# A change to a kernel

A Trainium2 kernel in raw Bass. Each change is traced through the code before it is run; then its result is given, and at the end why.

## The inputs

The reference program's inputs, by name, type and shape:

~~~text
x: float32 [4096, 256]
adj: int32 [4096, 4096]
L0_gnn_W_self: float32 [256, 256]
L0_gnn_b_self: float32 [256]
L0_gnn_W_nb: float32 [256, 256]
L0_gnn_b_nb: float32 [256]
L0_gnn_W_comb: float32 [512, 256]
L0_gnn_b_comb: float32 [256]
L0_ffn_Wg: float32 [256, 8]
L0_ffn_bg: float32 [8]
L0_ffn_W1: float32 [8, 256, 256]
L0_ffn_b1: float32 [8, 256]
L0_ffn_W2: float32 [8, 256, 256]
L0_ffn_b2: float32 [8, 256]
~~~

## The kernel

This version passes the check below. Parts that the changes do not touch are left out, as marked.

~~~python
import math
from contextlib import ExitStack
import concourse.bass as bass
from concourse import mybir
ALU = mybir.AluOpType
ACT = mybir.ActivationFunctionType
AX = mybir.AxisListType
F32 = mybir.dt.float32
F16 = mybir.dt.float16
F8 = mybir.dt.float8e4
BF16 = mybir.dt.bfloat16
I32 = mybir.dt.int32
U32 = mybir.dt.uint32
P = 128
Q = 32
G = P // Q
EPS = 1e-5
XS = 2.0 ** 11
def gnn_moe_kernel(nc, x, adj, W_self, b_self, W_nb, b_nb, W_comb, b_comb, Wg, bg, W1, b1, W2, b2, out):
    N, D = x.shape
    E, _, H = W1.shape
    NT = N // P
    B = 4
    NG = NT // B
    KT = D // P
    NQ = N // G
    TT = 2 * P
# ... lines 28 to 35 left out
    SEG = NG // 2 + 1
    RUNS = SEG * E
    def done_by(k):
        return (2 * B * P * (max(k, NG // 2 - 1) + 1) + E * (TT - 1)) // TT
# ... lines 40 to 42 left out
    x_v = x.rearrange("(g k c e) d -> g k c (e d)", g=G, k=NG, c=Q, e=B)
    out_v = out.rearrange("(g k c e) d -> g k c (e d)", g=G, k=NG, c=Q, e=B)
    adj_q = adj.rearrange("n (g j) -> (n g) j", g=G)
    adj_v = adj.rearrange("(b k r e) (g j) -> k e g r b j", b=G, k=NG, r=Q, e=B, g=G)
    yp_v = yp_dram[0:2 * N, :].rearrange("(k p e) d -> k p (e d)", k=NG, p=P, e=2 * B)
    with ExitStack() as ctx:
        def sb(name, shape, dt):
            return ctx.enter_context(nc.sbuf_tensor(name, shape, dt))
        def sem(name):
            return ctx.enter_context(nc.semaphore(name))
        bank = [ctx.enter_context(nc.psum_tensor(f"bank{i}", [P, 512], F32)) for i in range(8)]
# ... lines 54 to 60 left out
        cbank = bank[1]
# ... lines 62 to 73 left out
        stage = sb("stage", [P, 4, 2, NQ], I32)
        mask = sb("mask", [P, 2, G, NQ], F8)
# ... lines 76 to 79 left out
        wg_f = sb("wg_f", [P, KT, E], F32)
# ... lines 81 to 83 left out
        bcol = sb("bcol", [P, 2, KT], F32)
# ... lines 85 to 88 left out
        ones = sb("ones", [P, P], F16)
        iota8 = sb("iota8", [P, E], F32)
        region = sb("region", [P, 1, E + 1], F32)
        carry = sb("carry", [P, NG], F32)
# ... lines 93 to 110 left out
        m100 = sb("m100", [P, 1], F32)
# ... lines 112 to 163 left out
        wraw = cut_setup(4 * KT * D).rearrange("p (w t n) -> p w t n", w=4, t=KT)
# ... lines 165 to 170 left out
        bbig = cut_setup(2 * KT * P).rearrange("p (w t n) -> p w t n", w=2, t=KT)
        ZR = 8
        zT = cut_setup(ZR * 2 * KT * P).bitcast(F16).rearrange("p (r h q n) -> p r h q n", r=ZR, h=2, q=2 * KT)
        b2_bc = z_flat[:, :].bitcast(F32)[:, 0:E * H].rearrange("p (e n) -> p e n", e=E)
        ring = stage[:, :, :, :].rearrange("p a b c -> p (a b c)").bitcast(F32)
# ... lines 176 to 203 left out
        passed = cut_late(2 * RUNS).rearrange("p (a r) -> p a r", a=2)
        col = cut_late(2)
        runi = cut_late(EB).bitcast(I32)
        diag = cut_late(EB).bitcast(F16).rearrange("p (a t) -> p a t", a=2)
        tabps = fold[0][:, 0:2 * EB]
        etp16 = [b_[:, :].bitcast(F16) for b_ in tps]
# ... lines 210 to 216 stand in the diff
        s_wtp, s_wtc, s_fold, s_wfh, s_scw = (sem(n) for n in (
            "weights_transposed", "wT_copied", "weights_folded", "fold_hi", "fold_scales"))
        s_gi = sem("gather_indices")
        s_fmx, s_fmr, s_fch, s_wf, s_bb, s_cp, s_cb = (sem(n) for n in (
            "fold_max", "fold_max_sums", "fold_chain", "fold_split", "bias_spread", "const_product", "const_row"))
        s_st, s_ve, s_rs, s_nb = sem("stats_chain"), sem("variance"), sem("rstd"), sem("norm_scales")
        s_xhA, s_xhP, s_ztp, s_zth, s_ztl = (sem(n) for n in (
            "normalised_by_scalar", "normalised_by_pool", "z_transposed", "zT_hi", "zT_lo"))
# ... lines 225 to 231 stand in the diff
            "normalised2", "hi2", "lo2", "transposed2", "transposed2_copied", "logits_product"))
        s_lg = sem("logits")
        s_rc, s_both, s_sl, s_rkp, s_slot = (sem(n) for n in ("route_chain", "one_hots", "slot_chain", "ranks", "slots"))
        s_sc = [sem("first_half_dispatched"), sem("second_half_dispatched")]
        s_ew, s_emx, s_emr, s_ech, s_es, s_eh, s_el = (sem(n) for n in (
            "expert_weights_loaded", "expert_max", "expert_max_sums", "expert_chain", "expert_scales",
            "expert_hi", "expert_lo"))
        s_tch, s_tab, s_dum = (sem(n) for n in ("table_chain", "tables", "dummies_written"))
        s_padw, s_gap, s_pow, s_eb = sem("pads_written"), sem("logit_gaps"), sem("gap_powers"), sem("power_base")
        s_er = [sem(f"expert_rows_loaded{i}") for i in range(R)]
        s_etp, s_idc, s_exT, s_ehp, s_eg, s_ehi, s_elo, s_eyp, s_ey = (sem(n) for n in (
            "e_transposed", "e_numbers_copied", "e_transposed_copied", "e_hidden_product", "e_hidden", "e_hidden_hi", "e_hidden_lo",
            "e_out_product", "e_out"))
        s_ysc = [sem(f"outputs_scattered{i}") for i in range(RY)]
        s_padr, s_yh, s_tdg, s_tps = sem("pad_places"), sem("last_half_of_pairs_loaded"), sem("table_columns"), sem("table_spread")
        s_g2, s_gt = sem("gate_steps"), sem("outputs_weighted")
        s_yl, s_o1, s_o2, s_out = [sem(f"pairs_loaded{i}") for i in range(Y)], sem("first_added"), sem("second_added"), sem("out_written")
# ... lines 249 to 261 left out
        def div(t, u, known, lag, n):
            return (known - lag) // n if known is not None else (unroll[0] // n) * kreg[0] + (u - lag) // n
# ... lines 264 to 275 left out
        def live(known, lag, total=None):
            total = NT if total is None else total
            return known is None or 0 <= known - lag < total
# ... lines 279 to 281 left out
                          pad[:, :, :].to_broadcast((P, 2, RW))).then_inc(s_padw, 16)
        OWN, PAIRS, AHEAD = 2 * B, NT // 2, 5
        UNIT = 2.0 ** -19
        def z_row(t):
            return z_hi[:, at(t), 0:D].rearrange("p o d -> p (o d)")
        def pair(ps):
# ... lines 288 to 295 stand in the diff
            for lag in lags:
                if live(known, lag, ET):
                    held[lag] = kept.get(u - lag)
                    if held[lag] is None:
                        held[lag] = eng.value_load(tab[0:1, 1, at(t - lag)], min_val=0, max_val=E - 1)
                    kept[u - lag] = held[lag]
            held["tiles"] = {j: r for j, r in kept.items() if j > u - max(lags)}
        XCUT = (0, 1, 2, 4, 6, NG)
        def load_x(eng, i, quadrants):
            a, b = XCUT[i:i + 2]
            for g in quadrants:
                eng.dma_start(x_sb[Q * g:Q * g + Q, B * a:B * b, :].rearrange("p (k e) d -> p k (e d)", e=B),
                              x_v[g, a:b].rearrange("k c n -> c k n")).then_inc(s_x[i], 16)
        def write_half(eng, h):
            eng.wait_ge(s_o2, NG + h)
            t = NT - B + h * B // 2
            for g in range(G):
                eng.dma_start(out_v[g, NG - 1, :, h * B // 2 * D:(h + 1) * B // 2 * D],
                              x_sb[Q * g:Q * g + Q, t:t + B // 2, :].rearrange("p e d -> p (e d)")).then_inc(s_out, 16)
        def apart(eng):
            eng.nop(nofuse=True)
        block = ctx.enter_context(nc.Block())
        @block.sync
# ... lines 319 to 335 stand in the diff
            def load_expert(k):
                if k:
                    sp.wait_ge(s_el, 2 * k)
                for w, m in enumerate((W1, W2)):
                    sp.dma_start(wst[:, w], m[k].rearrange("(t p) n -> p t n", p=P)).then_inc(s_ew, 16)
            def write_dummy(i):
                q = E * CAP + i * TT
                sp.dma_start(xs_dram[q:q + TT, :].rearrange("(p s) n -> p s n", s=2),
                             pad[:, :, :].to_broadcast((P, 2, RW))).then_inc(s_dum, 16)
            for t in range(NT):
                load_adj(t)
                if t == 0:
                    sp.dma_start(const_bc[:, :], b_comb.rearrange("(o n) -> o n", o=1).to_broadcast((P, D))).then_inc(s_bc, 16)
                    sp.dma_start(bg_bc[:, :], bg.rearrange("(o n) -> o n", o=1).to_broadcast((P, E))).then_inc(s_bc, 16)
# ... lines 350 to 356 stand in the diff
                write_dummy(i)
            def load_rows(t):
                if t == 0:
                    sp.wait_ge(s_sc[0], 16 * NT)
                if t == EA:
                    sp.wait_ge(s_dum, 16 * DUM)
                    sp.wait_ge(s_padw, 16 * E)
                    sp.wait_ge(s_tab, 4)
                    sp.wait_ge(s_sc[1], 16 * NT)
                if t == R:
                    sp.wait_ge(s_padr, 1)
                    for e in range(E):
                        write_pad(sp, e)
                a = t % R
                if t >= R:
                    sp.wait_ge(s_etp, t - R + 1)
                    sp.wait_ge(s_idc, t - R + 1)
                    apart(sp)
                row = sp.value_load(tab[0:1, 0, at(t)], min_val=0, max_val=ROWS - TT)
                sp.dma_start(erow_f[:, a], xs_dram[bass.ds(row, TT), :].rearrange("(p s) n -> p s n", s=2)).then_inc(s_er[a], 16)
                if t == R - 1:
                    sp.wait_ge(s_mm, NT)
                    sp.dma_start(b2_bc[:, :, :].rearrange("p e n -> p (e n)"),
                                 b2.rearrange("(o e) n -> o (e n)", o=1).to_broadcast((P, E * H))).then_inc(s_b2, 16)
            def load_pairs(k):
                if k == 0 or done_by(k) > done_by(k - 1):
                    for a in range(RY):
                        sp.wait_ge(s_ysc[a], 32 * -(-(done_by(k) - a) // RY))
                if k >= Y:
                    sp.wait_ge(s_o2, k - Y + 1)
                if k < NG - 1:
                    sp.dma_start(yin[k % Y].rearrange("p e k n -> p (e k n)"), yp_v[k]).then_inc(s_yl[k % Y], 16)
                else:
                    for h in range(2):
                        sp.dma_start(yin[k % Y][:, h * B // 2:(h + 1) * B // 2].rearrange("p e k n -> p (e k n)"),
                                     yp_v[k, :, h * B * D:(h + 1) * B * D]).then_inc((s_yl[k % Y], s_yh)[h], 16)
            def write_out(k):
                sp.wait_ge(s_o2, k + 1)
                for g in range(G):
                    sp.dma_start(out_v[g, k], x_sb[Q * g:Q * g + Q, B * k:B * k + B, :].rearrange("p e d -> p (e d)")).then_inc(s_out, 16)
# ... lines 397 to 400 left out
            for k in range(Y, NG):
# ... lines 402 to 404 left out
            write_out(NG - 2)
            write_half(sp, 0)
            sp.wait_ge(s_out, 16 * G * (NG + 1))
        @block.gpsimd
        def _(pool):
# ... lines 410 to 419 left out
            gp.iota(row32[:, :, TOK:TOK + 1], [[2 * B * P, NG], [2, B], [0, 1]], base=0, channel_multiplier=2 * B).then_inc(s_io, 1)
# ... lines 421 to 430 left out
            def rstd(k):
# ... lines 432 to 434 left out
                gp.tensor_tensor(nbx[:, at(B * k, B)], mean[:, at(B * k, B)], rs[:, at(B * k, B)], ALU.mult).then_inc(s_nb, 1)
            def gather(t):
                s = 2 * (t % 2) + 1
                if t >= 2:
                    pool.wait_ge(s_mA, t - 1)
                for b in (2, 3):
                    gp.indirect_dma_start(
                        out=stage[:, s, b - 2, :], out_offset=None, in_=adj_q[:, :],
                        in_offset=bass.IndirectOffsetOnAxis(ap=gidx[:, 0:1], axis=0),
                        element_offset=(b * NQ + t // B * P + t % B) * N).then_inc(s_adj[s], 16)
# ... lines 445 to 457 left out
            def normalise(t):
                gp.tensor_scalar(x_row(t), flat(x_sb, t), rs[:, at(t)], nbx[:, at(t)], ALU.mult, ALU.add).then_inc(s_xhP, 1)
# ... lines 460 to 464 left out
                                 const_bc[:, :].rearrange("p (o d) -> p o d", o=1).to_broadcast((P, B, D)), ALU.add).then_inc(s_sfc, 1)
            for k in range(NG):
                rstd(k)
                if k == 1:
                    gather(0)
                if k >= OWN // B:
# ... lines 471 to 490 stand in the diff
            for s in range(GATE_STEPS + 1):
                if s > HOT and s % B == (HOT + 1) % B and (s - HOT) // B < NG - 1:
                    powers_of_e((s - HOT) // B)
                if s == LAST_POWERS:
                    powers_of_e(NG - 1)
                if 0 <= s - X1 < NT:
                    t = s - X1
                    pool.wait_ge(s_ve2, t + 1)
# ... lines 499 to 507 stand in the diff
            def scatter(t):
                a = t % RY
                pool.wait_ge(s_idc, t + 1)
                pool.wait_ge(s_gt, t + 1)
                for s in range(2):
# ... lines 513 to 518 left out
        def _(act):
            sc = nc.scalar
            act.dma_start(wraw[:, 2:4].rearrange("p w t n -> p (w t) n"),
                          W_comb.rearrange("(t p) n -> p t n", p=P)).then_inc(s_w, 16)
            for i in range(len(XCUT) - 1):
                load_x(act, i, (2, 3))
            act.wait_ge(s_cst, 1)
            sc.activation(unused[:, :], m100[:, :], ACT.Sigmoid)
            def masks(t, u, known):
                s = 2 * (u % 2) + 1
                act.wait_ge(s_adj[s], 32 * (div(t, u, known, 0, 2) + 1))
                if known is None or known >= 2:
                    act.wait_ge(s_T, t - 1)
# ... lines 532 to 537 stand in the diff
                    sc.activation(x_row(t), flat(x_sb, t), ACT.Identity, bias=nbx[:, at(t)], scale=rs[:, at(t)]).then_inc(s_xhA, 1)
            def zt_hi(i):
                act.wait_ge(s_ztp, i + 1)
                if i >= ZR:
                    act.wait_ge(s_sp, i - ZR + 1)
                sc.copy(zT[:, i % ZR, 0].rearrange("p q n -> p (q n)"), zps[i % 3][:, :]).then_inc(s_zth, 1)
            for w in range(2):
                act.wait_ge(s_wtp, w + 1)
                sc.copy(wT[:, w].rearrange("p t n -> p (t n)"), wps[w][:, :]).then_inc(s_wtc, 1)
            for k in range(OWN // B):
                normalise(k)
            for i in range(AHEAD - 1):
                zt_hi(i)
            act.wait_ge(s_scw, 2)
            for w in range(KT):
                sc.activation(wf[:, 0, w, :], fold[w][:, :], ACT.Copy, scale=scw[:, 0:1]).then_inc(s_wfh, 1)
            zt_hi(AHEAD - 1)
            for i in range(PAIRS):
                act.wait_ge(s_up, i + 1)
                sc.activation(z_hi[:, at(2 * i, 2), 0:D], pair(ups[i % 2]), ACT.Copy, scale=UNIT).then_inc(s_uh, 1)
                act.wait_ge(s_sp, i + 1)
                sc.activation(rows_f[:, at(2 * i, 2), 0:D], pair(sps[i % 2]), ACT.Copy, scale=scw[:, 2:3]).then_inc(s_self, 1)
                if i + AHEAD < PAIRS:
                    zt_hi(i + AHEAD)
                if i in MASKS:
                    t = MASKS.index(i)
                    masks(t, t, t)
            def main_step(t, u, known):
                if live(known, LOGIT):
                    act.wait_ge(s_tp2, t - LOGIT + 1)
                    if known is None or known - LOGIT >= 1:
                        act.wait_ge(s_lgp, t - LOGIT)
                    apart(act)
                    sc.copy(xT[:, :], tp2[:, :]).then_inc(s_xT2, 1)
                if live(known, NORM):
# ... lines 573 to 580 stand in the diff
                act.wait_ge(s_es, k + 1)
                for w in range(2):
                    sc.activation(w12[:, at(k), w, 0].rearrange("p o t n -> p (o t n)"), wst[:, w].rearrange("p t n -> p (t n)"),
                                  ACT.Copy, scale=s12[:, w:w + 1]).then_inc(s_eh, 1)
            steps(act, main_step, 3, NT + LOGIT, tail=1)
            sc.activation(unused[:, :], m100[:, :], ACT.Gelu)
            def gate_rows(j):
# ... lines 588 to 590 left out
                apart(act)
                for s in range(2):
                    last = sc.activation(ysb[:, a, s, :], ysb[:, a, s, :], ACT.Copy, scale=gate[:, a, s:s + 1])
                last.then_inc(s_gt, 1)
            def expert_step(t, u, known):
# ... lines 596 to 600 left out
                for h in range(KT):
                    act.wait_ge(s_ehp, 2 * t + h + 1)
                    sc.activation(ehid[:, u % 2, h, :], hps[2 * (u % 2) + h][:, 0:TT], ACT.Gelu,
                                  bias=b1c[:, bass.ds(ex, 1), h], scale=sc1[:, bass.ds(ex, 1)]).then_inc(s_eg, 1)
# ... lines 605 to 607 left out
                sc.activation(ehl[:, u % 2, 0].rearrange("p t n -> p (t n)"), ehid[:, u % 2].rearrange("p t n -> p (t n)"),
                              ACT.Copy, scale=shs[:, bass.ds(ex, 1)]).then_inc(s_ehi, 1)
# ... lines 610 to 613 left out
            act.wait_ge(s_b12, 16)
# ... lines 615 to 619 left out
        def _(dve):
            v = nc.vector
            def stats_a(k):
# ... lines 623 to 625 left out
                for e in range(B):
                    if e == 0:
                        apart(dve)
                    v.bn_aggr(mv[:, e, :], st6[:, e, :]).then_inc(s_st, 1)
                dve.wait_ge(s_st, 2 * B * (k + 1))
                v.tensor_scalar(mean[:, at(B * k, B)], mv[:, :, 0], -1.0, None, ALU.mult)
                v.tensor_scalar(ve[:, at(B * k, B)], mv[:, :, 1],
                                EPS, XS ** -2, ALU.add, ALU.mult).then_inc(s_ve, 1)
# ... lines 634 to 638 left out
            v.tensor_scalar(identf[:, :], diff[:, :], 0.0, None, ALU.is_equal).then_inc(s_idt, 1)
            v.tensor_scalar(ident[:, :], diff[:, :], 0.0, None, ALU.is_equal).then_inc(s_idt, 1)
            v.tensor_scalar(upper[:, :], diff[:, :], 0.0, None, ALU.is_gt).then_inc(s_idt, 1)
            v.memset(ones[:, :], 1.0).then_inc(s_idt, 1)
            v.memset(m100[:, :], -100.0).then_inc(s_cst, 1)
# ... lines 644 to 650 left out
            def stats(k):
                if k in XCUT:
                    dve.wait_ge(s_x[XCUT.index(k)], 16 * G)
                stats_a(k)
            def masks(t, u, known):
                s = 2 * (u % 2)
                if known is None or known >= 2:
# ... lines 658 to 667 stand in the diff
            def zt_lo(i):
                dve.wait_ge(s_zth, i + 1)
                v.tensor_tensor(zT[:, i % ZR, 1].rearrange("p q n -> p (q n)"), zps[i % 3][:, :],
                                zT[:, i % ZR, 0].rearrange("p q n -> p (q n)"), ALU.subtract).then_inc(s_ztl, 1)
            def fold_max(t):
                dve.wait_ge(s_fold, t + 1)
                v.tensor_reduce(fmx[:, 2 * t:2 * t + 1], fold[t][:, :], AX.X, ALU.max, apply_absolute_value=True).then_inc(s_fmx, 1)
# ... lines 675 to 691 stand in the diff
            ch(v.tensor_tensor(fmr[:, 0:1], fmr[:, 0:1], fmr[:, 2:3], ALU.max))
            powers(ch, fp2[:, :], fin[:, :], fmr[:, 0:2])
# ... lines 694 to 699 stand in the diff
            v.scalar_tensor_tensor(wg_s[:, 1], wg_f[:, :, :], scw[:, 1:2], wg_s[:, 0], ALU.mult, ALU.subtract).then_inc(s_wf, 1)
# ... lines 701 to 715 stand in the diff
                if i + AHEAD < PAIRS:
# ... lines 717 to 726 stand in the diff
                    i = t - NORM
                    dve.wait_ge(s_rs2, i + 1)
                    if known is None or known - NORM >= 2:
                        dve.wait_ge(s_hi2, i - 1)
                    v.tensor_scalar(xh[:, (u - NORM) % 2, :], flat(x_sb, i), mv2[:, (u - NORM) % 4, 0:1], rs[:, at(i)],
                                    ALU.subtract, ALU.mult).then_inc(s_xh2, 1)
                if live(known, X1):
                    j, r, p = t - X1, (u - X1) % 4, acc[(u - X1) % 2]
                    dve.wait_ge(s_mm, j + 1)
                    v.tensor_scalar(sdeg[:, r:r + 1], p[:, D:D + 1], 1.0, scw[:, 4:5], ALU.max, ALU.mult).then_inc(s_dg, 1)
# ... lines 737 to 740 left out
                    v.scalar_tensor_tensor(tsum[:, r % 2, :], p[:, 0:D], rdeg[:, r:r + 1], x_row(j), ALU.mult, ALU.add).then_inc(s_ts, 1)
                    dve.wait_ge(s_ts, j + 1)
                    v.scalar_tensor_tensor(flat(x_sb, j), tsum[:, r % 2, :], 0.0, flat(x_sb, j), ALU.max, ALU.add).then_inc(s_x1, 1)
                if live(known, NORM):
# ... lines 745 to 747 left out
                if live(known, X1):
                    dve.wait_ge(s_x1, j + 1)
                    apart(dve)
                    v.bn_stats(st6[:, r, :], flat(x_sb, j)).then_inc(s_s2, 1)
                    dve.wait_ge(s_s2, 2 * j + 1)
                    apart(dve)
# ... lines 754 to 763 stand in the diff
                    expert_scales(div(t, u, known, ESCALE, B))
                if u % B == ESPLIT % B and live(known, ESPLIT):
                    expert_lo(div(t, u, known, ESPLIT, B))
                if live(known, SCORE):
                    i = t - SCORE
                    dve.wait_ge(s_lgp, i + 1)
                    v.scalar_tensor_tensor(lg[:, (u - SCORE) % B, :], lbank[(u - SCORE) % 2][:, 0:E], scw[:, 3:4], bg_bc[:, :],
                                           ALU.mult, ALU.add).then_inc(s_lg, 1)
                if u % B == HOT % B and live(known, HOT):
                    choose(div(t, u, known, HOT, B))
                if t == NT + SLOT - 2 * B - 1:
                    slots(NG - 2)
                elif u % B == SLOT % B and live(known, SLOT) and t != NT + SLOT - 2 * B:
                    slots(div(t, u, known, SLOT, B))
                if known in (NT - 3, NT - 2, NT - 1):
                    table_early(known - NT + 3)
            def expert_max(k):
                dve.wait_ge(s_ew, 32 * (k + 1))
                dve.wait_ge(s_b12, 16)
# ... lines 783 to 785 left out
            def expert_scales(k):
# ... lines 787 to 790 left out
                ch(v.scalar_tensor_tensor(ecl[:, 2:3], emr[:, 0:1], float(D), ecl[:, 2:3], ALU.mult, ALU.add))
                powers(ch, ep2[:, :], ein[:, :], ecl[:, :])
                v.tensor_scalar(sc1[:, at(k)], ep2[:, 0:1], 2.0 ** -14 / XS, None, ALU.mult)
                v.tensor_scalar(shs[:, at(k)], ein[:, 2:3], 2.0 ** 14, None, ALU.mult)
                v.scalar_tensor_tensor(sc2[:, at(k)], ep2[:, 2:3], 2.0 ** -28, ep2[:, 1:2], ALU.mult, ALU.mult)
                v.tensor_scalar(s12[:, :], ein[:, 0:2], 2.0 ** 14, None, ALU.mult).then_inc(s_es, 1)
            def expert_lo(k):
                dve.wait_ge(s_eh, 2 * k + 2)
                for w in range(2):
                    v.scalar_tensor_tensor(w12[:, at(k), w, 1].rearrange("p o t n -> p (o t n)"),
                                           wst[:, w].rearrange("p t n -> p (t n)"), s12[:, w:w + 1],
                                           w12[:, at(k), w, 0].rearrange("p o t n -> p (o t n)"),
                                           ALU.mult, ALU.subtract).then_inc(s_el, 1)
            def choose(k):
# ... lines 805 to 808 left out
                apart(dve)
                for b_ in range(B):
                    last = v.max(top[:, b_, :], lg[:, b_, :])
                ch(last)
                v.tensor_tensor(dgap[:, :, :], top[:, :, 1:2], top[:, :, 0:1], ALU.subtract).then_inc(s_gap, 1)
                for b_ in range(B):
                    last = v.max_index(tidx[:, b_, :], top[:, b_, :], lg[:, b_, :])
                ch(last)
                ch(v.tensor_copy(tidf[:, :, :], tidx[:, :, 0:2]))
                v.tensor_copy(row32[:, at(B * k, B), EXP0:EXP0 + 1], tidf[:, :, 0:1])
                for c in range(2):
                    last = v.tensor_tensor(hot[:, c], spread(iota8), tidf[:, :, c:c + 1].to_broadcast((P, B, E)), ALU.is_equal)
                ch(last)
                ch(v.tensor_tensor(both[:, :, :], hot[:, 0], hot[:, 1], ALU.add))
                ch(v.tensor_scalar(base[:, 0, :], base[:, B, :], carry[:, at(k)], None, ALU.mult))
                for b_ in range(B - 1):
                    ch(v.tensor_tensor(base[:, b_ + 1, :], base[:, b_, :], both[:, b_, :], ALU.add))
# ... lines 826 to 828 left out
            def slots(k):
# ... lines 830 to 833 left out
                v.scalar_tensor_tensor(rows_f[:, at(B * k, B), DW:DW + 1], egap[:, :, :], -1.0,
                                       rows_f[:, at(B * k, B), W0:W0 + 1], ALU.add, ALU.mult)
# ... lines 836 to 838 left out
                if k >= NG // 2 - 1:
                    v.tensor_copy(cntt[:, k - NG // 2 + 1, :], tbank)
                if k == NG - 1:
                    v.tensor_tensor(padrow[:, :], tbank, region[:, 0, 0:E], ALU.add).then_inc(s_padr, 1)
                for c in range(2):
                    last = v.tensor_tensor(pick[:, c], hot[:, c], rk[:, :, :], ALU.mult)
                ch(last)
# ... lines 846 to 848 left out
            def table_early(part):
                ch = Chain(dve, s_tch, TCH[part])
                count, mine = cntt[:, 0, :], slice(0, EA)
                if part == 0:
# ... lines 853 to 857 left out
                    v.tensor_scalar(coef[:, :], nti[:, :], -float(TT), float(CAP), ALU.mult, ALU.add)
                    ch(v.tensor_tensor_scan(cinc[:, :], onesE[:, 0:E], nti[:, :], 0.0, ALU.mult, ALU.add))
                    ch(v.tensor_scalar(cmin[:, 1:E + 1], cinc[:, :], float(EA), None, ALU.min))
                    ch(v.tensor_tensor(early[:, :], cmin[:, 1:E + 1], cmin[:, 0:E], ALU.subtract))
                if part == 1:
# ... lines 863 to 865 left out
                    ch(v.tensor_tensor(tge, tge, spread(coef, EA), ALU.mult))
                if part == 2:
                    ch(v.tensor_reduce(tjmp[:, :], tge, AX.X, ALU.add))
                    v.tensor_scalar(tab[:, 1, mine], texp[:, mine], float(E - 1), None, ALU.min)
                    v.scalar_tensor_tensor(tab[:, 0, mine], tio[:, 0:EA], float(TT), tjmp[:, :], ALU.mult, ALU.add).then_inc(s_tab, 2)
            LCH = 10
            def table_columns():
                ch = Chain(dve, s_tch, LCH)
                v.tensor_scalar(full[:, 0:E], early[:, :], float(TT), None, ALU.mult)
# ... lines 875 to 881 left out
                ch(v.tensor_tensor_scan(cumB, onesE[:, :], nrun, 0.0, ALU.mult, ALU.add))
# ... lines 883 to 885 left out
                ch(v.scalar_tensor_tensor(passed[:, 1, :], cumB, tileP[:, 0:1], coefB, ALU.is_le, ALU.mult))
                ch(v.tensor_reduce(col, passed, AX.X, ALU.add))
                ch(v.scalar_tensor_tensor(col[:, 1:2], col[:, 1:2], tileP[:, 0:1], start[:, 0:1], ALU.add, ALU.add))
                v.tensor_scalar(diag[:, 0, :], ident[:, 0:EB], col[:, 0:1], None, ALU.mult)
                v.tensor_scalar(diag[:, 1, :], ident[:, 0:EB], col[:, 1:2], 1.0 / TT, ALU.mult, ALU.mult).then_inc(s_tdg, 1)
                assert ch.n == LATE_OPS
            LATE_OPS = 11
            def table_late():
# ... lines 894 to 899 left out
                v.tensor_scalar(tab[:, 0, mine], tabps[:, EB:2 * EB], float(TT), None, ALU.mult).then_inc(s_tab, 2)
            steps(dve, main_step, 4, NT + HOT - B + 1, tail=1)
            expert_of = {}
            def expert_step(t, u, known):
# ... lines 904 to 906 left out
                if live(known, 0, ET):
# ... lines 908 to 911 left out
                if live(known, 3, ET):
# ... lines 913 to 918 left out
                    v.scalar_tensor_tensor(ysb[:, a, :, :], fold[(u - 3) % 2][:, :].rearrange("p (s n) -> p s n", s=2),
                                           sc2[:, bass.ds(ex, 1)], b2_bc[:, bass.ds(ex, 1), :].to_broadcast((P, 2, H)),
                                           ALU.mult, ALU.add).then_inc(s_ey, 1)
                if live(known, 1, ET):
                    j, r, ex = t - 1, (u - 1) % 2, expert_of[1]
                    dve.wait_ge(s_ehi, j + 1)
                    v.scalar_tensor_tensor(ehl[:, r, 1].rearrange("p t n -> p (t n)"), ehid[:, r].rearrange("p t n -> p (t n)"),
                                           shs[:, bass.ds(ex, 1)], ehl[:, r, 0].rearrange("p t n -> p (t n)"),
                                           ALU.mult, ALU.subtract).then_inc(s_elo, 1)
# ... lines 928 to 930 left out
                    apart(dve)
                    v.scalar_tensor_tensor(gate2[:, r, :], erow32[:, b, :, EXP0], texp[:, at(j)], erow_f[:, b, :, DW],
                                           ALU.not_equal, ALU.mult).then_inc(s_g2, 1)
# ... lines 934 to 939 left out
                if known in COMBINE:
                    combine(COMBINE.index(known))
# ... lines 942 to 954 left out
            for k in range(len(COMBINE), NG - 1):
                combine(k)
            for h in range(2):
                dve.wait_ge(*((s_yl[Y - 1], 16 * (NG // Y)), (s_yh, 16))[h])
# ... lines 959 to 961 left out
                dve.wait_ge(s_o1, NG + h)
                v.tensor_tensor(xh_, xh_, yin[Y - 1][:, es, 1, :], ALU.add).then_inc(s_o2, 1)
        @block.tensor
        def _(pe):
            mm = nc.tensor.matmul
            PARTS = ((0, 0), (1, 0), (0, 1))
            pe.wait_ge(s_idt, 1)
            pe.wait_ge(s_w, 48)
            for w in range(2):
                for kt in range(KT):
                    for dt in range(KT):
                        last = nc.tensor.transpose(wps[w][:, kt * D + dt * P:kt * D + dt * P + P],
                                                   wraw[:, w, dt, kt * P:kt * P + P], identf[:, :])
                last.then_inc(s_wtp, 1)
            def fold_weights(dt):
                for w in range(2):
                    for kt in range(KT):
                        last = mm(fold[dt][:, w * D:w * D + D], wT[:, w, kt, dt * P:dt * P + P], wraw[:, 2 + w, kt, :],
                                  start=(kt == 0), stop=(kt == KT - 1))
                last.then_inc(s_fold, 1)
            def z_transpose(i):
                for t in (2 * i, 2 * i + 1):
                    if t < OWN:
                        pe.wait_ge(s_xhA, t + 1)
                    else:
                        pe.wait_ge(s_xhP, t - OWN + 1)
                if i >= 3:
                    pe.wait_ge(s_ztl, i - 2)
                apart(pe)
                for t in (0, 1):
                    for kt in range(KT):
                        q = KT * t + kt
                        last = nc.tensor.transpose(zps[i % 3][:, q * P:q * P + P], rows_f[:, 2 * i + t, kt * P:kt * P + P], identf[:, :])
                last.then_inc(s_ztp, 1)
# ... lines 996 to 1016 stand in the diff
                    if first:
                        pe.wait_ge(s_ul, i // 2 + 1)
                    a = maskT8[u % 4][:, i // B, :, i % B]
                    mm(acc[u % 2][:, 0:D + 1], a, z_hi[:, i, :], start=(i == 0), stop=False)
                    last = mm(acc[u % 2][:, 0:D], a, z_lo[:, i, :], start=False, stop=(i == NT - 1))
                return last
            def product(out_, lhs, w, first, final):
                n = 0
                for xp, wp in PARTS:
                    for kt in range(KT):
                        last = mm(out_, lhs(xp * KT + kt), w(wp, kt), start=(first and n == 0), stop=(final and n == 3 * KT - 1))
                        n += 1
                return last
            def ranks(t, u, known):
                if u % B == PR % B and live(known, PR):
                    k = div(t, u, known, PR, B)
                    pe.wait_ge(s_both, k + 1)
                    mm(rbank[:, 0:B * E], upper[:, :], both[:, :, :].rearrange("p b e -> p (b e)"), start=True, stop=False)
                    mm(rbank[:, 0:B * E], ones[:, :], base[:, 0:B, :].rearrange("p b e -> p (b e)"), start=False, stop=True)
                    mm(tbank, ones[:, :], base[:, B, :], start=True, stop=True).then_inc(s_rkp, 1)
            def main_step(t, u, known):
                if live(known, 0):
                    pe.wait_ge(s_T, t + 1)
                    if known is None or known >= 2:
                        pe.wait_ge(s_ts, t - 1)
                    apart(pe)
                    neighbours(u, 0, known == 0)
                if u % B == PM and PM <= known < NT + PM:
                    k = div(t, u, known, PM, B)
                    pe.wait_ge(s_emx, k + 1)
                    mm(emr, ones[:, :], emx[:, 0:3], start=True, stop=True).then_inc(s_emr, 1)
                if live(known, 0):
                    neighbours(u, 1, known == 0).then_inc(s_mm, 1)
                if t >= NT:
                    ranks(t, u, known)
                if live(known, PT):
# ... lines 1053 to 1056 left out
                    apart(pe)
                    for q in range(2 * KT):
                        last = nc.tensor.transpose(tp2[:, q * P:q * P + P],
                                                   row16[:, at(j), q * P:q * P + P].rearrange("p o d -> p (o d)"), ident[:, :])
                    last.then_inc(s_tp2, 1)
                if live(known, PL):
# ... lines 1063 to 1066 left out
                    product(lbank[(u - PL) % 2][:, 0:E], lambda q: xT[:, q * P:q * P + P], lambda wp, kt: wg_s[:, wp, kt, :],
# ... lines 1068 to 1071 left out
            for i in range(PAIRS):
                pe.wait_ge(s_ztl, i + 1)
                if i >= 2:
                    pe.wait_ge(s_ul, i - 1)
                    pe.wait_ge(s_self, i - 1)
                for ps, cols, done in ((ups[i % 2], slice(D, 2 * D), s_up), (sps[i % 2], slice(0, D), s_sp)):
                    for t in range(2):
                        last = product(ps[:, t * D:t * D + D], lambda q: zT[:, i % ZR, q // KT, t * KT + q % KT, :],
                                       lambda wp, kt: wf[:, wp, kt, cols], True, True)
# ... lines 1081 to 1086 stand in the diff
            def expert_step(t, u, known):
                if known == TAB1:
                    pe.wait_ge(s_tab, 4)
                if known == 1:
                    pe.wait_ge(s_lg, NT - 1)
                if known == 2:
                    pe.wait_ge(s_slot, NG)
                load_experts(pe, expert_of, (1, 2), t, u, known)
                if live(known, 0, ET):
                    a = u % R
                    pe.wait_ge(s_er[a], 16 * (div(t, u, known, 0, R) + 1))
                    for q in range(2 * KT):
                        for s in range(2):
                            last = nc.tensor.transpose(etp16[u % 2][:, q * TT + s * P:q * TT + s * P + P],
                                                       erow[:, a, s, q * P:q * P + P], ident[:, :])
                    last.then_inc(s_etp, 1)
                if live(known, 1, ET):
# ... lines 1104 to 1106 left out
                    for h in range(KT):
                        n = 0
                        for xp, wp in PARTS:
                            for kt in range(KT):
                                w = w12[:, bass.ds(ex, 1), 0, wp, kt, h * P:h * P + P].rearrange("p o n -> p (o n)")
                                last = mm(hps[2 * r + h][:, 0:TT], w, exT[:, r, (xp * KT + kt) * TT:(xp * KT + kt + 1) * TT],
                                          start=(n == 0), stop=(n == 3 * KT - 1))
                                n += 1
                        last.then_inc(s_ehp, 1)
                if known == 1:
                    pe.wait_ge(s_tdg, 1)
                    mm(tabps, ones[:, :], diag[:, :, :].rearrange("p a t -> p (a t)"), start=True, stop=True).then_inc(s_tps, 1)
                if known == 2:
                    pe.wait_ge(s_tab, 4)
                if live(known, 2, ET):
# ... lines 1122 to 1126 left out
                    for s in range(2):
                        n = 0
                        for xp, wp in PARTS:
                            for kt in range(KT):
                                w = w12[:, bass.ds(ex, 1), 1, wp, kt, :].rearrange("p o n -> p (o n)")
                                last = mm(fold[r][:, s * H:s * H + H], ehl[:, r, xp, kt, s * P:s * P + P], w,
                                          start=(n == 0), stop=(n == 3 * KT - 1))
                                n += 1
                    last.then_inc(s_eyp, 1)
# ... lines 1136 to 1158 left out
~~~

## The check

Each version is built for the chip and then run in the instruction-level simulator with its race detector on. The run must end, and the outputs must be finite and agree with the reference within bounds. A version can fail by a data race, a semaphore race, a deadlock, NaN or inf, wrong values, a read of memory that it has not written, or a refusal by the build. The simulator fills memory that was never written with NaN and refuses most reads of bytes that still belong to an earlier tile.

## Change 1, to the kernel above

~~~diff
--- before.py
+++ after.py
@@ -210,7 +210,7 @@
         mask32 = [mask[:, i].rearrange("p b j -> p (b j)").bitcast(U32).rearrange("p (b k w) -> p b k w", b=G, k=NG) for i in range(2)]
         maskT32 = [maskT[:, i].bitcast(U32).rearrange("p (k b w) -> p b k w", b=G, k=NG) for i in range(4)]
         maskT8 = [maskT[:, i].rearrange("p (k m e) -> p k m e", k=NG, e=B) for i in range(4)]
-        s_w, s_small, s_bc, s_b12 = sem("weights_loaded"), sem("small_loaded"), sem("rows_of_biases_loaded"), sem("expert_biases_loaded")
+        s_w, s_small, s_bcol, s_bc, s_b12 = sem("weights_loaded"), sem("small_loaded"), sem("bias_columns_loaded"), sem("rows_of_biases_loaded"), sem("expert_biases_loaded")
         s_x = [sem("x0_loaded"), sem("x1_loaded"), sem("x2_loaded"), sem("x4_loaded"), sem("x6_loaded")]
         s_iot, s_b2 = sem("table_iotas"), sem("b2_loaded")
         s_io, s_cst, s_idt, s_pad = sem("iotas"), sem("constants"), sem("identity"), sem("pad_rows")
@@ -225,7 +225,7 @@
         s_up, s_sp, s_uh, s_ul, s_self, s_sfc = (sem(n) for n in (
             "neighbour_product", "self_product", "neighbour_hi", "neighbour_lo", "self_copied", "self_and_const"))
         s_adj = [sem(f"adj_loaded{i}") for i in range(4)]
-        s_mD, s_mA, s_T, s_mm = sem("mask_by_vector"), sem("mask_by_scalar"), sem("mask_transposed"), sem("neighbours_summed")
+        s_mD, s_mA, s_mB, s_T, s_mm = sem("mask_by_vector"), sem("mask_by_scalar"), sem("second_mask_by_scalar"), sem("mask_transposed"), sem("neighbours_summed")
         s_dg, s_ts, s_x1, s_s2, s_ve2, s_rs2 = (sem(n) for n in (
             "degree_chain", "acc_read", "x1_made", "stats2_chain", "variance2", "rstd2"))
         s_xh2, s_hi2, s_lo2, s_tp2, s_xT2, s_lgp = (sem(n) for n in (
@@ -288,8 +288,8 @@
             return ps[:, :].rearrange("p (a d) -> p a d", a=2)
         def x_row(t):
             return rows_f[:, at(t), 0:D].rearrange("p o d -> p (o d)")
-        MASKS, HELD = (0, 2, 5, 8, 11, 13), 4
-        FIRST = len(MASKS)
+        MASKS, HELD, MADE = (3, 5, 7, 9, 11, 13), 4, 2
+        STATS = {0: 4, 1: 5, 2: 6, 4: 7}
         def load_experts(eng, held, lags, t, u, known):
             kept = {j: r for j, r in held.get("tiles", {}).items() if u > 0}
             held["tiles"] = {}
@@ -319,17 +319,17 @@
         def _(sp):
             for w, m in enumerate((W_self, W_nb)):
                 sp.dma_start(wraw[:, w], m.rearrange("(t p) n -> p t n", p=P)).then_inc(s_w, 16)
-            for i in range(3):
+            load_x(sp, 0, (0, 1))
+            sp.dma_start(wg_f[:, :, :], Wg.rearrange("(t p) n -> p t n", p=P)).then_inc(s_small, 16)
+            for i in range(1, len(XCUT) - 1):
                 load_x(sp, i, (0, 1))
-            sp.dma_start(wg_f[:, :, :], Wg.rearrange("(t p) n -> p t n", p=P)).then_inc(s_small, 16)
             for w, b_ in enumerate((b_self, b_nb)):
-                sp.dma_start(bcol[:, w, :], b_.rearrange("(t p) -> p t", p=P), allow_slow_non_contiguous=True).then_inc(s_small, 16)
-            for i in range(3, len(XCUT) - 1):
-                load_x(sp, i, (0, 1))
+                sp.dma_start(bcol[:, w, :], b_.rearrange("(t p) -> p t", p=P), allow_slow_non_contiguous=True).then_inc(s_bcol, 16)
             def load_adj(t):
                 s = 2 * (t % 2)
                 if t >= 2:
                     sp.wait_ge(s_mD, t - 1)
+                    sp.wait_ge(s_mB, t - 1)
                 for b in range(2):
                     for g in (0, 2, 1, 3):
                         sp.dma_start(stage[Q * g:Q * g + Q, s, b, :], adj_v[t // B, t % B, g, :, b, :]).then_inc(s_adj[s], 16)
@@ -350,7 +350,7 @@
                 if t % B == 3:
                     load_expert((t - 3) // B)
             sp.wait_ge(s_tab, 2)
-            sp.wait_ge(s_mA, NT)
+            sp.wait_ge(s_mB, NT)
             sp.wait_ge(s_mD, NT)
             sp.wait_ge(s_pad, 2)
             for i in range(DUM):
@@ -471,20 +471,20 @@
                     pool.wait_ge(s_nb, k + 1)
                     for t in range(B * k, B * k + B):
                         normalise(t)
-                if k in (3, 5, 6):
-                    gather((3, 5, 6).index(k) + 1)
+                if k in (3, 6, 7):
+                    gather((3, 6, 7).index(k) + 1)
             pool.dma_start(b1c[:, :, :], b1.rearrange("e (t p) -> p e t", p=P), allow_slow_non_contiguous=True).then_inc(s_b12, 16)
             self_and_const(0)
+            gather(4)
             self_and_const(1)
-            gather(4)
             self_and_const(2)
+            gather(5)
             self_and_const(3)
-            gather(5)
+            gather(6)
             self_and_const(4)
             self_and_const(5)
-            gather(6)
+            gather(7)
             self_and_const(6)
-            gather(7)
             self_and_const(7)
             LAST_POWERS = NT + X1
             sent = 0
@@ -499,9 +499,9 @@
                     gp.tensor_tensor(rs[:, t:t + 1], ve[:, t:t + 1], mhalf[:, 0:1], ALU.pow).then_inc(s_rs2, 1)
                 if PL + 2 <= s < NT:
                     pool.wait_ge(s_lgp, s - PL - 1)
-                if FIRST <= s < NT - 2:
-                    gather(s + 2)
-                for _ in range(1 if s < NT - 2 else 2):
+                if HELD <= s < NT - 2 - MADE:
+                    gather(s + 2 + MADE)
+                for _ in range(1 if s < NT - 2 - MADE else 2):
                     if sent < B * ((s - SLOT + (s == LAST_POWERS - 1)) // B + 1):
                         dispatch(sent)
                         sent += 1
@@ -532,6 +532,10 @@
                 apart(act)
                 sc.activation(mask[:, u % 2, 2:4, :], stage[:, s], ACT.Sigmoid, bias=m100[:, 0:1], scale=200.0,
                               saturate=False).then_inc(s_mA, 1)
+                act.wait_ge(s_adj[s - 1], 128 * (div(t, u, known, 0, 2) + 1))
+                apart(act)
+                sc.activation(mask[:, u % 2, 1, :], stage[:, s - 1, 1, :], ACT.Sigmoid, bias=m100[:, 0:1], scale=200.0,
+                              saturate=False).then_inc(s_mB, 1)
             def normalise(k):
                 act.wait_ge(s_nb, k + 1)
                 for t in range(B * k, B * k + B):
@@ -573,8 +577,8 @@
                     act.wait_ge(s_xh2, t - NORM + 1)
                     apart(act)
                     sc.copy(row16[:, at(t - NORM), 0:D].rearrange("p o d -> p (o d)"), xh[:, (u - NORM) % 2, :]).then_inc(s_hi2, 1)
-                if live(known, 0) and known >= FIRST:
-                    masks(t, u, known)
+                if HELD <= known < NT - MADE:
+                    masks(t + MADE, u + MADE, known + MADE)
                 if u % B == ESPLIT % B and live(known, ESPLIT):
                     expert_hi(div(t, u, known, ESPLIT, B))
             def expert_hi(k):
@@ -658,10 +662,10 @@
                     dve.wait_ge(s_T, t - 1)
                 dve.wait_ge(s_adj[s], 128 * (div(t, u, known, 0, 2) + 1))
                 apart(dve)
-                v.tensor_scalar(mask[:, u % 2, 0:2, :], stage[:, s], 0.0, None, ALU.is_gt, saturate=False).then_inc(s_mD, 1)
+                v.tensor_scalar(mask[:, u % 2, 0, :], stage[:, s, 0, :], 0.0, None, ALU.is_gt, saturate=False).then_inc(s_mD, 1)
             def mask_transpose(t, u, known):
                 dve.wait_ge(s_mD, t + 1)
-                dve.wait_ge(s_mA, t + 1)
+                dve.wait_ge(s_mB, t + 1)
                 if known is None or known >= 4:
                     dve.wait_ge(s_mm, t - 3)
                 v.transpose(maskT32[u % 4], mask32[u % 2]).then_inc(s_T, 1)
@@ -675,17 +679,11 @@
             stats(0)
             stats(1)
             stats(2)
-            dve.wait_ge(s_small, 16 * 3)
-            dve.wait_ge(s_idt, 4)
+            fold_max(0)
+            dve.wait_ge(s_small, 16)
             v.tensor_reduce(fmx[:, 1:2], wg_f[:, :, :].rearrange("p t n -> p (t n)"), AX.X, ALU.max, apply_absolute_value=True).then_inc(s_fmx, 1)
-            for w in range(2):
-                for t in range(KT):
-                    v.tensor_scalar(bbig[:, w, t, :], ones[:, :], bcol[:, w, t:t + 1], None, ALU.mult).then_inc(s_bb, 1)
-            fold_max(0)
-            stats(3)
             fold_max(1)
             zt_lo(0)
-            zt_lo(1)
             dve.wait_ge(s_fmr, 1)
             ch = Chain(dve, s_fch, 0)
             ch(v.tensor_copy(fmr[:, :], fms))
@@ -694,6 +692,7 @@
             v.tensor_scalar(scw[:, 0:2], fin[:, :], 2.0 ** 14, None, ALU.mult).then_inc(s_scw, 1)
             v.tensor_scalar(scw[:, 2:4], fp2[:, :], 2.0 ** -14 / XS, None, ALU.mult).then_inc(s_scw, 1)
             v.tensor_scalar(scw[:, 4:5], fin[:, 0:1], 2.0 ** 14 * XS * UNIT, None, ALU.mult).then_inc(s_scw, 1)
+            zt_lo(1)
             dve.wait_ge(s_scw, 3)
             v.tensor_scalar(wg_s[:, 0], wg_f[:, :, :], scw[:, 1:2], None, ALU.mult).then_inc(s_wf, 1)
             dve.wait_ge(s_wf, 1)
@@ -701,15 +700,22 @@
             for t in range(KT):
                 dve.wait_ge(s_wfh, t + 1)
                 v.scalar_tensor_tensor(wf[:, 1, t, :], fold[t][:, :], scw[:, 0:1], wf[:, 0, t, :], ALU.mult, ALU.subtract).then_inc(s_wf, 1)
+            dve.wait_ge(s_idt, 4)
             for i in range(2, AHEAD):
                 zt_lo(i)
+            stats(3)
+            def biases():
+                dve.wait_ge(s_bcol, 32)
+                for w in range(2):
+                    for t in range(KT):
+                        v.tensor_scalar(bbig[:, w, t, :], ones[:, :], bcol[:, w, t:t + 1], None, ALU.mult).then_inc(s_bb, 1)
             def const_row():
                 dve.wait_ge(s_bc, 32)
                 dve.wait_ge(s_cp, 1)
                 v.tensor_tensor(const_bc[:, :], cbank[:, 0:D], const_bc[:, :], ALU.add).then_inc(s_cb, 1)
             for i in range(PAIRS):
-                if i in (0, 2, 4, 6):
-                    stats(NG // 2 + i // 2)
+                if i in STATS:
+                    stats(STATS[i])
                 dve.wait_ge(s_uh, i + 1)
                 v.scalar_tensor_tensor(z_lo[:, at(2 * i, 2), :], pair(ups[i % 2]), UNIT, z_hi[:, at(2 * i, 2), 0:D],
                                        ALU.mult, ALU.subtract).then_inc(s_ul, 1)
@@ -717,10 +723,12 @@
                     zt_lo(i + AHEAD)
                 if i in MASKS:
                     t = MASKS.index(i)
+                    if 0 < t <= HELD:
+                        mask_transpose(t - 1, t - 1, t - 1)
                     masks(t, t, t)
-                    if t < HELD:
-                        mask_transpose(t, t, t)
                 if i == 1:
+                    biases()
+                if i == 4:
                     const_row()
             def main_step(t, u, known):
                 if live(known, NORM):
@@ -754,10 +762,10 @@
                     v.bn_aggr(mv2[:, r, :], st6[:, r, :]).then_inc(s_s2, 1)
                     dve.wait_ge(s_s2, 2 * j + 2)
                     v.tensor_scalar(ve[:, at(j)], mv2[:, r, 1:2], EPS, XS ** -2, ALU.add, ALU.mult).then_inc(s_ve2, 1)
-                if FIRST <= known < NT:
-                    masks(t, u, known)
                 if HELD <= known < NT:
                     mask_transpose(t, u, known)
+                if HELD <= known < NT - MADE:
+                    masks(t + MADE, u + MADE, known + MADE)
                 if u % B == EMAX % B and live(known, EMAX):
                     expert_max(div(t, u, known, EMAX, B))
                 if u % B == ESCALE % B and live(known, ESCALE):
@@ -996,21 +1004,20 @@
             pe.wait_ge(s_wtc, 2)
             fold_weights(0)
             fold_weights(1)
-            z_transpose(0)
-            z_transpose(1)
+            for i in range(3):
+                z_transpose(i)
             pe.wait_ge(s_fmx, 3)
             pe.wait_ge(s_idt, 4)
             mm(fms, ones[:, :], fmx[:, 0:3], start=True, stop=True).then_inc(s_fmr, 1)
-            z_transpose(2)
-            z_transpose(3)
-            pe.wait_ge(s_bb, 2 * KT)
-            pe.wait_ge(s_scw, 1)
-            for w in range(2):
-                for kt in range(KT):
-                    last = mm(cbank[:, 0:D], bbig[:, w, kt, :], wraw[:, 2 + w, kt, :],
-                              start=(w + kt == 0), stop=(w + kt == KT))
-            last.then_inc(s_cp, 1)
-            z_transpose(4)
+            for i in range(3, AHEAD):
+                z_transpose(i)
+            def const_product():
+                pe.wait_ge(s_bb, 2 * KT)
+                for w in range(2):
+                    for kt in range(KT):
+                        last = mm(cbank[:, 0:D], bbig[:, w, kt, :], wraw[:, 2 + w, kt, :],
+                                  start=(w + kt == 0), stop=(w + kt == KT))
+                last.then_inc(s_cp, 1)
             def neighbours(u, half, first):
                 n = NT // 2
                 for i in range(n * half, n * half + n):
@@ -1081,6 +1088,8 @@
                     last.then_inc(done, 1)
                 if i + AHEAD < PAIRS:
                     z_transpose(i + AHEAD)
+                if i == 3:
+                    const_product()
             pe.wait_ge(s_cst, 6)
             steps(pe, main_step, 3, LAST_RANKS)
             expert_of = {}
~~~

### Trace

1. Hunks in order.
- Semaphores: adds `s_bcol` and `s_mB`.
- Schedule: `MASKS` becomes (3,5,7,9,11,13), `MADE`=2, `STATS` is new, `FIRST` goes.
- Sync: x loads reordered, bias columns counted on `s_bcol`, `load_adj` also waits on `s_mB`, and the final `s_mA` wait becomes `s_mB`.
- Pool: gathers moved, `gather(s + 2 + MADE)`.
- Scalar: makes mask block 1; main-loop masks run two tiles ahead.
- Vector: masks only block 0; transposes wait on `s_mB`; `stats(3)`, `zt_lo(1)`, biases and `const_row` move.
- Tensor: `z_transpose(2)` goes before the `fms` product, and `const_product` (`cbank`=bank[1]) goes to pair 3.
`XCUT` and the eight `self_and_const` calls give NG=8, NT=32, PAIRS=16.

2. Small loads. `s_small` now gets 16 from `wg_f` alone, and its only printed waiter asks for 16. The two `bcol` loads give 32, and `biases()` waits for 32. The full count covers both DMAs, so no partial completion can satisfy it. Each `s_x[i]` still gets four loads.

3. Mask coverage. The prologue makes tiles 0..5 at pairs 3,5,7,9,11,13. Main steps 4..29 make 6..31. Transposes run 0..3 at pairs 5,7,9,11, then 4..31 in the main loop. Nothing is missed or doubled. Adding 2 keeps the parity of `u`, and `div` gets known+2, so for tile 6 it asks 128*4 on the even semaphore: tiles 0,2,4,6 give exactly 512. The comparison `HELD <= known` needs an integer; the old `known >= FIRST` did too.

4. Stage reuse. Could Sync overwrite block 1 while Scalar reads it? `load_adj(t)` waits for both `s_mD` and `s_mB` at t-1, so tile t-2 is finished in both readers. Scalar waits on `s_adj[s - 1]` for the full 128 per load before reading. The gather waits on `s_mA`, whose instruction reads the odd stage slot. Each stage region has its own guard.

5. Mask buffers. Vector writes block 0, Scalar 1 and 2:4. Both first wait `s_T` >= t-1, i.e. transpose t-2 done. `mask_transpose` waits `s_mD` and `s_mB`. Does dropping `s_mA` expose blocks 2:4? The `s_mA` activation precedes the `s_mB` one on Scalar, and the Trainium skill (PSUM page) calls ScalarE's queue strict FIFO. FIFO issue alone would not be completion, but the increments sit on engine instructions. The kernel relies on this form of last-instruction increment in `last.then_inc(s_gt, 1)`. Operands are [P, NQ] on both sides, int32 SBUF to fp8 SBUF, the same types as the old blocks.

6. Prologue trips. At pair 5, Vector does transpose 0 (needs masks 0 from pair 3), then masks(1). At pair 7, transpose 1, then masks(2) needs `s_T`>=1. At 11, transpose 3, then masks(4) needs 3. At 13, masks(5) needs 4, and four exist. Main step 4 issues transpose 4 (Scalar made tile 4 at pair 11), then masks(6) needs `s_T`>=5. Step 29 transposes 29, then makes 31; steps 30 and 31 only transpose.

7. Pool order. `gather(2)` at k=6 needs `s_mA`>=1, from Scalar pair 3. That pair needs `zt_hi(8)`, tiles 16 and 17, k=4, already normalised. `gather(3)` at k=7 needs pair 5, whose `zt_hi(10)` needs k=5. Tiles of k=7 are first needed at pair 9. `gather(4)` needs masks(2) at pair 7, which uses `gather(2)` and transpose 0. `gather(7)` needs masks(5) at pair 13, using `gather(5)`. In main step s, `gather(s+4)` needs masks(s+2), made at Scalar step s; steps 4..27 gather 8..31. No cycle appears.

8. Main-step cycle. Scalar step s now waits `s_T`>=s+1, so on Vector step s. Vector's transpose s needs `s_mB`>=s+1 from Scalar step s-2, and `s_hi2` values come before masks on Scalar. `s_mm`>=s-3 is Tensor step s-4. These all point backwards.

9. Expert loads. Could Sync be blocked? `load_expert(1)` follows `load_adj(7)` and waits `s_el`>=2. Vector masks(8), now at step 6, needs `load_adj(8)` behind it. `expert_lo(0)` runs at step ESPLIT, after the masks in a step, so ESPLIT must be at most 5 (formerly at most 7). Generally 4(k-1)+ESPLIT < 4k+2 gives the same bound. ESPLIT is in left-out lines. `u % B == PM` puts the maximum product at PM<=3, so a scale step and a split soon after fit; nothing printed shows a breach.

10. Startup. Tensor z_transpose 0..2 need tiles 0..5 from Scalar, fed by stats 0 and 1. `fms` needs three `s_fmx`; Vector gives all three without waiting on it. z_transpose(4) needs `zt_lo(1)`, after the scale writes and independent of `s_wfh`. Scalar writes both `wf[:, 0, w, :]` tiles before `zt_hi(4)`. `stats(3)` ends before pair 0; z_transpose(6), the first reader of k=3, is at pair 1. `STATS` supplies 4,5,6,7 in order.

11. `cbank`. Could bank[1] hold a live pair product at pair 3? In the old order the row was read at Vector pair 1 after `s_ul`, while Tensor could already run pair 3 (`s_ul`>=2) and all three `zps`; so bank[1] is none of `ups`, `sps`, `zps`. The dropped `s_scw` wait is covered: pair 3 waits `s_ztl`>=4, and `zt_lo(3)` follows the `fms` copy, the scale writes and all reads of `fold`. `const_row` at pair 4 waits `s_cp`, whose product waits `s_bb` from pair 1 and z_transpose(8), which needs `zt_lo(5)` from pair 0. No loop.

12. Setup memory. `wraw` and `bbig` live longer. Later tenants are left out. The `wst` load follows `load_adj(3)`, which needs masks(1) at Scalar pair 5, after `s_up`>=6, hence after the constant product. The moved `s_idt` wait still precedes the read of `ones`.

13. Late reuse. `ring` over stage needs all mask reads ended: `s_mB` 32 and `s_mD` 32 give that, the last `s_mA` instruction being ahead on Scalar.

14. Weighing. No printed line breaks. The riskiest new access is Scalar's read of `stage[:, s - 1, 1, :]`, closed by `sp.wait_ge(s_mB, t - 1)`. What remains is the unseen ESPLIT bound (a deadlock if above 5) and unseen setup overlaps. The forecast is a pass.

Verdict before the run: it passes the check (chance of passing: 77 in 100).

### Result

The version passed the check. It also gave the right result on a Trainium2 chip.

## Why change 1 passed

A near version failed with a semaphore race:

~~~text
SemaphoreRace: DVE (I-4621) waits for semaphore $102 rows_of_biases_loaded >= 32, which can be met by SP (I-65) (incremented it to 16), SP (I-66) (incremented it to 32) and also by SP (I-75) (incremented it to 48), SP (I-76) (incremented it to 64): on hardware the wait may pass after either.
~~~

From that version to this one:

~~~diff
--- before.py
+++ after.py
@@ -211,5 +211,5 @@
         maskT32 = [maskT[:, i].bitcast(U32).rearrange("p (k b w) -> p b k w", b=G, k=NG) for i in range(4)]
         maskT8 = [maskT[:, i].rearrange("p (k m e) -> p k m e", k=NG, e=B) for i in range(4)]
-        s_w, s_small, s_bc, s_b12 = sem("weights_loaded"), sem("small_loaded"), sem("rows_of_biases_loaded"), sem("expert_biases_loaded")
+        s_w, s_small, s_bcol, s_bc, s_b12 = sem("weights_loaded"), sem("small_loaded"), sem("bias_columns_loaded"), sem("rows_of_biases_loaded"), sem("expert_biases_loaded")
         s_x = [sem("x0_loaded"), sem("x1_loaded"), sem("x2_loaded"), sem("x4_loaded"), sem("x6_loaded")]
         s_iot, s_b2 = sem("table_iotas"), sem("b2_loaded")
@@ -325,5 +325,5 @@
                 load_x(sp, i, (0, 1))
             for w, b_ in enumerate((b_self, b_nb)):
-                sp.dma_start(bcol[:, w, :], b_.rearrange("(t p) -> p t", p=P), allow_slow_non_contiguous=True).then_inc(s_bc, 16)
+                sp.dma_start(bcol[:, w, :], b_.rearrange("(t p) -> p t", p=P), allow_slow_non_contiguous=True).then_inc(s_bcol, 16)
             def load_adj(t):
                 s = 2 * (t % 2)
@@ -706,10 +706,10 @@
             stats(3)
             def biases():
-                dve.wait_ge(s_bc, 32)
+                dve.wait_ge(s_bcol, 32)
                 for w in range(2):
                     for t in range(KT):
                         v.tensor_scalar(bbig[:, w, t, :], ones[:, :], bcol[:, w, t:t + 1], None, ALU.mult).then_inc(s_bb, 1)
             def const_row():
-                dve.wait_ge(s_bc, 64)
+                dve.wait_ge(s_bc, 32)
                 dve.wait_ge(s_cp, 1)
                 v.tensor_tensor(const_bc[:, :], cbank[:, 0:D], const_bc[:, :], ALU.add).then_inc(s_cb, 1)
~~~

The easiest place to break is the move of the bias-column loads off `s_small`, so `wg_f` can be waited for alone. `biases()` must know that both `bcol` columns have landed. This version counts them on their own semaphore, `.then_inc(s_bcol, 16)`, and `dve.wait_ge(s_bcol, 32)` equals everything that semaphore ever receives.

The near version counted them on `s_bc`, which the `const_bc` and `bg_bc` loads also increment. SP I-65 and I-66 are the `bcol` loads. Eight `load_adj(0)` DMAs follow, so I-75 and I-76 are the two row loads. All four could be in flight before the DVE wait for 32, and the checker reported that later increments could meet it. The message states that rule. The Trainium skill's DMA page gives the mechanism: engines finish independently, so increments of a later DMA can fill the count before an earlier one has landed. `biases()` could then read stale `bcol`.

The split also leaves `s_bc` with only its two row loads, so `const_row` waits for 32, its full total, instead of 64.

The new Scalar read of stage block 1 is guarded by `sp.wait_ge(s_mB, t - 1)` against reloading and by the 128-per-load wait before reading.

The trace in hindsight. The forecast was right. Step 2 decided the place that the near version broke: two loads, 32 counts, one semaphore, "no partial completion can satisfy it". It did not go on to recount `s_bc`, where two row loads give the 32 that `const_row` asks for. Steps 3 to 8 close the two-tile lead.

Step 9's limit on `ESPLIT` and step 12's setup overlaps rested on left-out lines. Step 11 inferred bank separation from the old order. The pass settles these for the checker, and the correct chip result agrees. The final weighing named the stage read as riskiest, while the recorded near failure lay in the semaphore split.

To carry over. When a change moves DMA loads to another completion semaphore, list every DMA that increments it and can be in flight at each wait. A wait for a partial total is unsafe if a later load's increment of that semaphore is ordered neither after the wait nor after the increments that the wait counts.
